# A change to a kernel

A Trainium2 kernel in raw Bass. Each change is traced through the code before it is run; then its result is given, and at the end why.

## The inputs

From the reference program:

~~~python
kernel_name = 'mk_flamingo_gated_d2_seqx_r4_698d0b'
~~~

The reference program's inputs, by name, type and shape:

~~~text
x: float32 [32, 112, 256]
ctx_768: float32 [32, 375, 192]
g_xattn: float32 [2]
g_ffn: float32 [2]
L0_xattn_Wq: float32 [256, 256]
L0_xattn_Wk: float32 [256, 192]
L0_xattn_Wv: float32 [256, 192]
L0_xattn_Wo: float32 [256, 256]
L0_xattn_bo: float32 [256]
L0_ffn_W: float32 [256, 256]
L0_ffn_b: float32 [256]
L0_ffn_lora_down: float32 [4, 100]
L0_ffn_lora_up: float32 [50, 4]
L0_ffn_down_aux: float32 [100, 256]
L0_ffn_up_aux: float32 [256, 50]
L1_xattn_Wq: float32 [256, 256]
L1_xattn_bq: float32 [256]
L1_xattn_Wk: float32 [192, 256]
L1_xattn_bk: float32 [256]
L1_xattn_Wv: float32 [192, 256]
L1_xattn_bv: float32 [256]
L1_ffn_W_qkv: float32 [256, 768]
L1_ffn_b_qkv: float32 [768]
L1_ffn_W_gate: float32 [256, 8]
L1_ffn_b_gate: float32 [8]
L1_ffn_W_experts: float32 [8, 256, 256]
L1_ffn_b_experts: float32 [8, 256]
~~~

## The kernel

This version passes the check below. Parts that the changes do not touch are left out, as marked.

~~~python
import math
from contextlib import ExitStack
import concourse.bass as bass
from concourse import mybir
F32 = mybir.dt.float32
F16 = mybir.dt.float16
U32 = mybir.dt.uint32
ALU = mybir.AluOpType
ACT = mybir.ActivationFunctionType
AX = mybir.AxisListType
P = 128
SX = 16.0
SW = 256.0
SM = 1024.0
STAGES = 5
SHIFT2 = math.log(16) * 4 * SX ** 2
EPS = 1e-5
DMA = 16
PEEL = 5
class Chain:
    def __init__(self, sem, steps, by=1):
        self.sem, self.steps, self.by = sem, steps.split(), by
    def after(self, step, b):
        return b * (self.by * len(self.steps)) + self.by * (self.steps.index(step) + 1)
def past(b):
    return not (isinstance(b, int) and b < 0)
def flamingo_kernel(nc, x, ctx_T, ctx_n, consts, consts16, k_init, gates, bias_rows, w_lin, lora_downT, down_aux, lora_upT, up_auxT,
                    w_l1v, w_l1qT, w_l1kT, b_l1q, w_qk, w_vg, b_stack, w_exp, b_exp, out):
    NB, LQ, D = x.shape
    _, LKP, NKC, DN = ctx_n.shape
    LK = LKP * NKC
    KD = D // P
    H0, HD0 = 4, D // 4
    H1, HD1 = 16, D // 16
    E = w_exp.shape[2]
    NG = 4
    with ExitStack() as ctx:
        def sb(name, shape, dt=F32):
            return ctx.enter_context(nc.sbuf_tensor(name, shape, dt))
        def pair(name, shape):
            return sb(name + "_hi", shape, F16), sb(name + "_lo", shape, F16)
        def chain(name, steps, by=1):
            return Chain(ctx.enter_context(nc.semaphore(name)), steps, by)
        def sem(name):
            return ctx.enter_context(nc.semaphore(name))
        quad = ctx.enter_context(nc.psum_tensor("quad", [P, 4, 512], F32))
        bankD, bankC, bankB, bankE = (ctx.enter_context(nc.psum_tensor(f"bank{n}", [P, 512], F32)) for n in "DCBE")
# ... lines 48 to 62 left out
        WQ, WK, WV, WO, WF = range(5)
# ... lines 64 to 68 left out
        RANK, UDIM = lora_upT.shape[0], up_auxT.shape[0]
# ... lines 70 to 74 left out
        NQK, NVG = 2 * D, D + E
        wqk, wvg = sb("wqk", [P, KD, NQK]), sb("wvg", [P, KD, NVG])
        wqk_hi, wqk_lo = pair("wqks", [P, KD, NQK])
        wvg_hi, wvg_lo = pair("wvgs", [P, KD, NVG])
        NST = DN + NQK + NVG
        stack_f = sb("stack_f", [2, NST])
        stack_h = sb("stack_h", [2, NST], F16)
        stack = sb("stack", [P, NST], F16)
        b_A = stack[:, 0:DN]
        b_qk = stack[:, DN:DN + NQK]
        b_vg = stack[:, DN + NQK:NST]
        wex = sb("wex", [P, KD, E, D])
        wex_hi, wex_lo = pair("wexs", [P, KD, E, D])
        bex = sb("bex", [P, D])
        bex16 = sb("bex16", [P, D], F16)
        ctf = sb("ctf", [P, KD, LK])
        kvA, kvB = sb("kvA", [P, 3, LK], F16), sb("kvB", [P, 3, LK], F16)
        kc0 = sb("kc0", [P, 2, LK], F16)
        kcA, kcB, kcm = (sb(n, [P, LK], F16) for n in ("kcA", "kcB", "kcm"))
        ctn = sb("ctn", [LKP, NKC, DN])
        k_hi, k_lo = pair("k", [P, KD, LK])
        v0 = sb("v0", [LKP, NKC, H0, HD0 + 1])
        xin, xg = sb("xin", [LQ, D]), sb("xg", [LQ, D])
        x1, x1g = sb("x1", [LQ, D]), sb("x1g", [LQ, D])
        x2, x2g = sb("x2", [LQ, D]), sb("x2g", [LQ, D])
        x3, acc, xout = sb("x3", [LQ, D]), sb("acc", [LQ, D]), sb("xout", [LQ, D])
        ln_st = [sb(f"ln{n}_st", [LQ, 6]) for n in range(4)]
        ln_mv = [sb(f"ln{n}_mv", [LQ, 2]) for n in range(4)]
        ln_ve = [sb(f"ln{n}_ve", [LQ, 1]) for n in range(4)]
        ln_rs = [sb(f"ln{n}_rs", [LQ, 1]) for n in range(4)]
        xn = [sb(f"xn{n}", [LQ, D]) for n in range(4)]
        xT = [pair(f"xT{n}", [P, KD, LQ]) for n in range(4)]
        q_hi, q_lo = pair("q", [P, KD, LQ])
        mx0, m0h = sb("mx0", [LQ, P]), sb("m0h", [P, LQ], F16)
        p0T = sb("p0T", [LKP, 2, NKC, 2, LQ])
        rec0, o0 = sb("rec0", [LQ, H0]), sb("o0", [LQ, D])
        oT_hi, oT_lo = pair("oT", [P, KD, LQ])
        qp_hi, qp_lo = pair("qp", [P, KD, LQ])
        mx1, m1h = sb("mx1", [LQ, 1]), sb("m1h", [P, LQ], F16)
        p1T = sb("p1T", [LKP, NKC, LQ])
        z = sb("z", [P, KD, LQ])
# ... lines 116 to 130 left out
        prep, prep_pe, prep_act, prep_pool = sem("prep_dve"), sem("prep_pe"), sem("prep_act"), sem("prep_pool")
        ct_in, cn_in, x_in = chain("ct_in", "c", DMA), chain("cn_in", "c", DMA), chain("x_in", "x", DMA)
# ... lines 133 to 135 left out
        ctT = [chain(f"ctT{n}", "hi lo") for n in range(2)]
        kps = chain("kps", "ps hi lo")
        vps = chain("vps", "ps copy")
# ... lines 139 to 168 left out
        def at(i):
            return [i - s if 0 <= i - s < NB else None for s in range(STAGES)]
        def iterations(eng, body):
            for i in range(PEEL):
                body(*at(i))
            with eng.Fori(PEEL, NB) as i:
                body(i, i - 1, i - 2, i - 3, i - 4)
            for i in range(NB, NB + STAGES - 1):
                body(*at(i))
        @block.sync
        def _(sp):
# ... lines 180 to 185 left out
            def load_ctx_T(b):
                if past(b - 1):
                    sp.wait_ge(ctT[0].sem, ctT[0].after("lo", b - 1))
                    sp.wait_ge(ctT[1].sem, ctT[1].after("lo", b - 1))
                sp.dma_start(ctf[:], ctx_T[b]).then_inc(ct_in.sem, DMA)
            def load_ctx_n(c):
                if past(c - 1):
                    sp.wait_ge(zs.sem, zs.after("ps", c - 1))
                sp.dma_start(ctn[:], ctx_n[c]).then_inc(cn_in.sem, DMA)
            def load_x(b):
                if past(b - 1):
                    sp.wait_ge(xg_s.sem, xg_s.after("sum", b - 1))
                    sp.wait_ge(ln[0].sem, ln[0].after("xn", b - 1))
                sp.dma_start(xin[:], x[b]).then_inc(x_in.sem, DMA)
            def copy_B_to_C(b):
                sp.wait_ge(copyAB.sem, copyAB.after("c", b))
                if past(b - 1):
                    sp.wait_ge(st1.sem, st1.after("ps", b - 1))
                sp.dma_start(kc0[:], kvB[:, 0:2, :]).then_inc(copyBC.sem, DMA)
                sp.dma_start(kcA[0:64, :], kvB[0:64, 2, :]).then_inc(copyBC.sem, DMA)
                sp.dma_start(kcA[64:P - 1, :], kvB[65:P, 2, :]).then_inc(copyBC.sem, DMA)
                sp.dma_start(kcB[0:64, :], kvB[0:64, 2, :]).then_inc(copyBC.sem, DMA)
                sp.dma_start(kcm[32:33, :], kvB[64:65, 2, :]).then_inc(copyBC.sem, DMA)
            def copy_A_to_B(a):
                sp.wait_ge(ctT[0].sem, ctT[0].after("lo", a))
                sp.wait_ge(ctT[1].sem, ctT[1].after("lo", a))
                if past(a - 1):
                    sp.wait_ge(copyBC.sem, copyBC.after("m", a - 1))
                sp.dma_start(kvB[:], kvA[:]).then_inc(copyAB.sem, DMA)
            def store(d):
                sp.wait_ge(fin.sem, fin.after("sum", d))
                sp.dma_start(out[d], xout[:]).then_inc(stored.sem, DMA)
# ... lines 218 to 228 left out
            def body(a, b, c, d, e, more):
                A, B, C, DD, EE = (v is not None for v in (a, b, c, d, e))
                if A: load_x(a)
                if C: load_ctx_n(c)
                if A and more: load_ctx_T(a + 1)
                if B: copy_B_to_C(b)
                if A: copy_A_to_B(a)
                if EE: store(e)
# ... lines 237 to 245 left out
        def _(pe):
            mm = pe.matmul
            def group(o, terms):
                for n, (w, m) in enumerate(terms):
                    last = mm(o, w, m, start=(n == 0), stop=(n == len(terms) - 1))
                return last
            def three(wh, wl, mh, ml):
                return [(wh, mh), (wh, ml), (wl, mh)]
# ... lines 254 to 265 left out
            pe.wait_ge(prep, PREP)
            pe.wait_ge(prep_pool, POOL_PREP)
            pe.wait_ge(loads[0], 7 * DMA)
            def kv_terms(w, cols, keys, stationary_w):
                wh, wl = lin_hi[:, w, :, cols], lin_lo[:, w, :, cols]
                xh, xl, xs = kvA[:, 0, keys], kvA[:, 1, keys], kvA[:, 2, keys]
                terms = [(wh[:, 0], xh), (wh[:, 0], xl), (wl[:, 0], xh), (wh[:, 1], xs), (wl[:, 1], xs)]
                return terms if stationary_w else [(m, w) for w, m in terms]
            def project_k(a):
                pe.wait_ge(ctT[0].sem, ctT[0].after("lo", a))
                pe.wait_ge(ctT[1].sem, ctT[1].after("lo", a))
                if past(a - 1):
                    pe.wait_ge(st0[0].sem, st0[0].after("exp", a - 1))
                for m in range(KD):
                    last = group(quad[:, m, 0:LK], kv_terms(WK, slice(m * P, (m + 1) * P), slice(0, LK), True))
                last.then_inc(kps.sem, 1)
            def project_v(a):
                if past(a - 1):
                    pe.wait_ge(st0[1].sem, st0[1].after("exp", a - 1))
                for c in range(NKC):
                    last = group(quad[0:LKP, 2 + c // 2, c % 2 * D:(c % 2 + 1) * D],
                                 kv_terms(WV, slice(0, D), slice(c * LKP, (c + 1) * LKP), False))
                last.then_inc(vps.sem, 1)
            def norm_T(n, b, bank, free, step, fb):
                pe.wait_ge(ln[n].sem, ln[n].after("xn", b))
                if past(fb):
                    pe.wait_ge(free.sem, free.after(step, fb))
                for c in range(KD):
                    last = pe.transpose(bank[:, c * LQ:(c + 1) * LQ], xn[n][:, c * P:(c + 1) * P], ident[0:LQ, 0:LQ])
                last.then_inc(xTs[n].sem, 1)
            def project_q(b):
                pe.wait_ge(xTs[0].sem, xTs[0].after("lo", b))
                h, l = xT[0]
                for m in range(KD):
                    cols = slice(m * P, (m + 1) * P)
                    last = group(bankB[:, m * LQ:(m + 1) * LQ], [t for c in range(KD) for t in three(
                        lin_hi[:, WQ, c, cols], lin_lo[:, WQ, c, cols], h[:, c, :], l[:, c, :])])
                last.then_inc(qs.sem, 1)
            def scores0(b):
                pe.wait_ge(qs.sem, qs.after("hi", b))
                pe.wait_ge(kps.sem, kps.after("lo", b))
                pe.wait_ge(vps.sem, vps.after("copy", b))
                if past(b - 3):
                    pe.wait_ge(st2[1].sem, st2[1].after("exp", b - 3))
                for h in range(H0):
                    r, c = slice(h % 2 * HD0, h % 2 * HD0 + HD0), h // 2
                    last = mm(quad[0:LQ, h, 0:LK], q_hi[r, c, :], k_hi[r, c, :], start=True, stop=True)
                    if h % 2:
                        last.then_inc(sh0[h // 2].sem, 1)
            def max0_T(b):
                pe.wait_ge(sh0[0].sem, sh0[0].after("max", b))
                pe.wait_ge(sh0[1].sem, sh0[1].after("max", b))
                pe.wait_ge(qs.sem, qs.after("lo", b))
                pe.transpose(bankB[:, 0:LQ], mx0[:], ident[0:LQ, 0:LQ]).then_inc(mt0.sem, 1)
# ... lines 320 to 332 left out
            def values0(b):
                pe.wait_ge(st0[0].sem, st0[0].after("exp", b))
                pe.wait_ge(st0[1].sem, st0[1].after("exp", b))
                for h in range(H0):
                    last = group(bankB[0:LQ, h * (HD0 + 1):(h + 1) * (HD0 + 1)],
                                 [(p0T[:, h % 2, c, h // 2, :], v0[:, c, h, :]) for c in range(NKC)])
                last.then_inc(pv0.sem, 1)
            def out0_T(b):
                pe.wait_ge(pv0.sem, pv0.after("norm", b))
                for c in range(KD):
                    last = pe.transpose(bankB[:, c * LQ:(c + 1) * LQ], o0[:, c * P:(c + 1) * P], ident[0:LQ, 0:LQ])
                last.then_inc(ot_s.sem, 1)
            def project_o(b):
                pe.wait_ge(ot_s.sem, ot_s.after("lo", b))
                group(bankB[0:LQ, 0:D], [t for c in range(KD) for t in three(
                    oT_hi[:, c, :], oT_lo[:, c, :], lin_hi[:, WO, c, :], lin_lo[:, WO, c, :])]).then_inc(wo_s.sem, 1)
            def ffn0(c_):
                pe.wait_ge(xTs[1].sem, xTs[1].after("lo", c_))
                h, l = xT[1]
                group(bankB[0:LQ, 0:D], [t for c in range(KD) for t in three(
                    h[:, c, :], l[:, c, :], lin_hi[:, WF, c, :], lin_lo[:, WF, c, :])]).then_inc(f0_s.sem, 1)
            def query_keys(c_):
                pe.wait_ge(xTs[2].sem, xTs[2].after("lo", c_))
                h, l = xT[2]
                for m in range(KD):
                    cols = slice(m * P, (m + 1) * P)
                    last = group(bankC[:, m * LQ:(m + 1) * LQ], [t for c in range(KD) for t in three(
                        A_hi[:, c, cols], A_lo[:, c, cols], h[:, c, :], l[:, c, :])] + [(b_A[:, cols], ones16)])
                last.then_inc(qps.sem, 1)
            def scores1(c_):
                pe.wait_ge(qps.sem, qps.after("lo", c_))
                pe.wait_ge(copyBC.sem, copyBC.after("m", c_))
                group(bankC[0:LQ, 0:LK], [(qp_hi[:, 0, :], kc0[:, 0, :]), (qp_hi[:, 1, :], kcA[:])]).then_inc(sh1.sem, 1)
            def max1_T(c_):
                pe.wait_ge(sh1.sem, sh1.after("max", c_))
                pe.transpose(bankC[0:1, 0:LQ], mx1[:], ident[0:LQ, 0:LQ]).then_inc(mt1.sem, 1)
            def scores1_T(c_):
                pe.wait_ge(mt1.sem, mt1.after("copy", c_))
                for c in range(NKC):
                    keys = slice(c * LKP, (c + 1) * LKP)
                    last = group(bankC[0:LKP, c * LQ:(c + 1) * LQ], [
                        (kc0[:, 0, keys], qp_hi[:, 0, :]), (kc0[:, 0, keys], qp_lo[:, 0, :]), (kc0[:, 1, keys], qp_hi[:, 0, :]),
                        (kcA[:, keys], qp_hi[:, 1, :]), (kcB[:, keys], qp_lo[:, 1, :]), (kcm[:, keys], m1h[:])])
                last.then_inc(st1.sem, 1)
            def sums1(c_):
                pe.wait_ge(st1.sem, st1.after("exp", c_))
                pe.wait_ge(cn_in.sem, cn_in.after("c", c_))
                for m in range(KD):
                    last = group(bankC[:, m * LQ:(m + 1) * LQ],
                                 [(ctn[:, c, m * P:(m + 1) * P], p1T[:, c, :]) for c in range(NKC)])
                last.then_inc(zs.sem, 1)
            def out1(c_):
                pe.wait_ge(zs.sem, zs.after("copy", c_))
                group(bankC[0:LQ, 0:D + 1], [(z[:, c, :], wv1[:, c, :]) for c in range(KD)]).then_inc(o1_s.sem, 1)
            def project_qk(d):
                pe.wait_ge(xTs[3].sem, xTs[3].after("lo", d))
                h, l = xT[3]
                for m in range(4):
                    cols = slice(m * P, (m + 1) * P)
                    last = group(bankD[:, m * LQ:(m + 1) * LQ], [t for c in range(KD) for t in three(
                        wqk_hi[:, c, cols], wqk_lo[:, c, cols], h[:, c, :], l[:, c, :])] + [(b_qk[:, cols], ones16)])
                last.then_inc(qk_s.sem, 1)
            def project_vg(d):
                pe.wait_ge(xTs[3].sem, xTs[3].after("lo", d))
                if past(d - 1):
                    pe.wait_ge(moe[NG - 1].sem, moe[NG - 1].after("odd", d - 1))
                h, l = xT[3]
                group(bankE[0:LQ, 0:NVG], [t for c in range(KD) for t in three(
                    h[:, c, :], l[:, c, :], wvg_hi[:, c, :], wvg_lo[:, c, :])] + [(ones16, b_vg)]).then_inc(vg_s.sem, 1)
            def scores2(d, a, b):
                pe.wait_ge(qk_s.sem, qk_s.after("khi", d))
                if a is not None:
                    pe.wait_ge(kps.sem, kps.after("lo", a))
                    pe.wait_ge(vps.sem, vps.after("copy", a))
                elif b is not None:
                    pe.wait_ge(st0[0].sem, st0[0].after("exp", b))
# ... lines 409 to 417 left out
            def max2_T(d):
                pe.wait_ge(sh2.sem, sh2.after("max_b", d))
                pe.wait_ge(acc_s.sem, acc_s.after("sum", d))
                pe.transpose(bankD[:, 0:LQ], mx2[:], ident[0:LQ, 0:LQ]).then_inc(mt2.sem, 1)
# ... lines 422 to 435 left out
            def experts(j, d):
                if j == 0:
                    pe.wait_ge(vg_s.sem, vg_s.after("exp", d))
                else:
                    pe.wait_ge(moe[j - 1].sem, moe[j - 1].after("odd", d))
                h, l = xT[3]
                cols = slice(2 * j, 2 * j + 2)
                group(bankE[0:LQ, 0:2 * D], [t for c in range(KD) for t in three(
                    h[:, c, :], l[:, c, :], wex_hi[:, c, cols].rearrange("p e n -> p (e n)"),
                    wex_lo[:, c, cols].rearrange("p e n -> p (e n)"))]).then_inc(moe[j].sem, 1)
            def values2(d):
                pe.wait_ge(st2[0].sem, st2[0].after("lo", d))
                pe.wait_ge(st2[1].sem, st2[1].after("lo", d))
                pe.wait_ge(vg_s.sem, vg_s.after("lo", d))
                pe.wait_ge(mt2.sem, mt2.after("copy", d))
                for h in range(H1):
                    c, n, s = h // 8, h % 8 // 2, h % 2
                    last = group(bankD[:, h * (HD1 + 1):(h + 1) * (HD1 + 1)], three(
                        p2_hi[:, n, 2 * c + s, :], p2_lo[:, n, 2 * c + s, :], v2_hi[:, h, :], v2_lo[:, h, :]))
                last.then_inc(pv2.sem, 1)
            def combine_T(d):
                pe.wait_ge(gate_s.sem, gate_s.after("bias", d))
                pe.wait_ge(qk_s.sem, qk_s.after("klo", d))
                pe.transpose(bankD[:, 0:LQ], cgb[:], ident[0:LQ, 0:LQ]).then_inc(cT_s.sem, 1)
            def expert_bias(d):
                pe.wait_ge(cT_s.sem, cT_s.after("copy", d))
                mm(bankD[0:LQ, 0:D], cT[:], bex16[:], start=True, stop=True).then_inc(cb_s.sem, 1)
            def body(a, b, c, d, e):
                A, B, C, DD, EE = (v is not None for v in (a, b, c, d, e))
                if EE: values2(e)
                if B: norm_T(0, b, bankB, f0_s, "x2", b - 1)
                if DD: norm_T(3, d, bankD, pv2, "norm", d - 1)
                if B: project_q(b)
                if DD: project_qk(d)
                if B: scores0(b)
                if DD: project_vg(d)
                if C: norm_T(2, c, bankC, o1_s, "x3", c - 1)
                if DD: experts(0, d)
                if B: max0_T(b)
                if C: query_keys(c)
                if B: scores0_T(0, b)
                if B: scores0_T(1, b)
                if C: scores1(c)
                if DD: experts(1, d)
                if A: project_k(a)
                if C: max1_T(c)
                if DD: combine_T(d)
                if DD: expert_bias(d)
                if A: project_v(a)
                if C: scores1_T(c)
                if B: values0(b)
                if C: sums1(c)
                if B: out0_T(b)
                if DD: scores2(d, a, b)
                if DD: experts(2, d)
                if DD: max2_T(d)
                if C: out1(c)
                if DD: scores2_T(d)
                if B: project_o(b)
                if B: norm_T(1, b, bankB, wo_s, "x1", b)
                if B: ffn0(b)
                if DD: experts(3, d)
            iterations(pe, body)
        @block.scalar
        def _(act):
            act.wait_ge(loads[0], 7 * DMA)
            act.activation(th[:], gate_in[:], ACT.Tanh).then_inc(prep_act, 1)
            def hi(ch, step, b, dst, src, scale, free, fstep, fb):
                act.wait_ge(ch.sem, ch.after(step, b))
                if past(fb):
                    act.wait_ge(free.sem, free.after(fstep, fb))
                act.activation(dst, src, ACT.Copy, scale=scale).then_inc(ch.sem, 1)
            def cols(bank, k, w, rows=P):
                return bank[0:rows, 0:k * w].rearrange("p (k w) -> p k w", k=k)
            def keys_hi(a):
                hi(kps, "ps", a, k_hi[:], quad[:, 0:2, 0:LK], 1 / SW, st0[1], "ps", a - 1)
            def values_copy(a):
                hi(vps, "ps", a, v0[:].rearrange("p c h e -> p (c h) e")[:, :, 0:HD0],
                   quad[0:LKP, 2:4, :].rearrange("p n (w e) -> p (n w) e", e=HD0)[:, 0:NKC * H0, :], 1 / (SX * SW), pv0, "ps",
                   a - 1)
            def max0_copy(b):
                hi(mt0, "ps", b, m0h[:], bankB[:, 0:LQ], 1 / SM, st0[1], "ps", b - 1)
            def exp0(g, b):
                act.wait_ge(st0[g].sem, st0[g].after("ps", b))
                if past(b - 1):
                    act.wait_ge(pv0.sem, pv0.after("ps", b - 1))
                cs = (slice(0, 2), slice(2, 3))[g]
                w = (4, 2)[g] * LQ
                act.activation(p0T[:, :, cs].rearrange("p r c j q -> p r (c j q)"), quad[0:LKP, 2 * g:2 * g + 2, 0:w],
                               ACT.Exp, scale=HD0 ** -0.5 / SX ** 2).then_inc(st0[g].sem, 1)
            def out0_hi(b):
                hi(ot_s, "ps", b, oT_hi[:], cols(bankB, KD, LQ), SX, wo_s, "ps", b - 1)
            def qp_first(c):
                act.wait_ge(qps.sem, qps.after("ps", c))
                if past(c - 1):
                    act.wait_ge(st1.sem, st1.after("ps", c - 1))
                act.activation(m1h[32:33, :], bankC[0:1, LQ:2 * LQ], ACT.Copy, scale=1 / SW).then_inc(qps.sem, 1)
            def max1_copy(c):
                hi(mt1, "ps", c, m1h[0:1, :], bankC[0:1, 0:LQ], 1 / SM, st1, "ps", c - 1)
            def exp1(c):
                act.wait_ge(st1.sem, st1.after("ps", c))
                if past(c - 1):
                    act.wait_ge(zs.sem, zs.after("ps", c - 1))
                act.activation(p1T[:], cols(bankC, NKC, LQ, LKP), ACT.Exp, scale=SX ** -2).then_inc(st1.sem, 1)
            def sums1_copy(c):
                hi(zs, "ps", c, z[:], cols(bankC, KD, LQ), 1.0, o1_s, "ps", c - 1)
            def qk_hi(d):
                act.wait_ge(qk_s.sem, qk_s.after("ps", d))
                if past(d - 1):
                    act.wait_ge(st2[0].sem, st2[0].after("ps", d - 1))
                for s in range(2):
                    last = act.activation(q2_hi[:, :, s, :], cols(bankD, KD, LQ), ACT.Identity, scale=parity[:, s:s + 1])
                last.then_inc(qk_s.sem, 1)
                act.activation(k2_hi[:], bankD[:, 2 * LQ:4 * LQ].rearrange("p (k w) -> p k w", k=KD), ACT.Copy,
                               scale=1 / SW).then_inc(qk_s.sem, 1)
            def v2_copy(d):
                act.wait_ge(vg_s.sem, vg_s.after("ps", d))
                if past(d - 1):
                    act.wait_ge(pv2.sem, pv2.after("ps", d - 1))
                act.activation(v2_hi[:, :, 0:HD1], bankE[0:LQ, 0:D].rearrange("p (h e) -> p h e", h=H1), ACT.Copy,
                               scale=1 / SW).then_inc(vg_s.sem, 1)
            def gate_exp(d):
                act.wait_ge(vg_s.sem, vg_s.after("negmax", d))
                if past(d - 1):
                    act.wait_ge(gate_s.sem, gate_s.after("recip", d - 1))
                act.activation(eg[:], bankE[0:LQ, D:D + E], ACT.Exp, bias=ng[:], scale=1 / (SX * SW), accum_out=sg[:])\
                    .then_inc(vg_s.sem, 1)
            def max2_copy(d):
                hi(mt2, "ps", d, m2h[:], bankD[:, 0:LQ], 1 / SM, st2[0], "ps", d - 1)
            def exp2(g, d):
                act.wait_ge(st2[0].sem, st2[0].after("ps", d))
                if past(d - 1):
                    act.wait_ge(pv2.sem, pv2.after("ps", d - 1))
                ps = quad[0:LQ, 2 * g:2 * g + 2, 0:4 * LQ].rearrange("p n (i q) -> p n i q", i=4)
                act.activation(p2_hi[:, 2 * g:2 * g + 2, :, 0:LQ], ps, ACT.Exp, scale=HD1 ** -0.5 / SX ** 2)\
                    .then_inc(st2[g].sem, 1)
                act.activation(p2T[:, 2 * g:2 * g + 2].rearrange("p n i q -> p n (i q)"),
                               quad[0:LQ, 2 * g:2 * g + 2, 0:4 * LQ], ACT.Exp, scale=HD1 ** -0.5 / SX ** 2)\
                    .then_inc(st2[g].sem, 1)
            def weigh_experts(j, d):
                act.wait_ge(moe[j].sem, moe[j].after("ps", d))
                act.wait_ge(gate_s.sem, gate_s.after("scaled", d))
                for n in range(2):
                    e = 2 * j + n
                    if past(d - 1):
                        act.wait_ge(moe_sum[j].sem, moe_sum[j].after("odd", d - 1))
                    act.activation(part[:, e, :], bankE[0:LQ, n * D:(n + 1) * D], ACT.Identity, scale=cgS[:, e:e + 1])\
                        .then_inc(moe[j].sem, 1)
            def xT_hi(n, b, bank, free, fstep):
                hi(xTs[n], "ps", b, xT[n][0][:], cols(bank, KD, LQ), SX, free, fstep, b - 1)
            def body(a, b, c, d, e):
                A, B, C, DD, EE = (v is not None for v in (a, b, c, d, e))
                if B: xT_hi(0, b, bankB, qs, "ps")
                if DD: xT_hi(3, d, bankD, moe[NG - 1], "ps")
                if B: hi(qs, "ps", b, q_hi[:], cols(bankB, KD, LQ), 1 / SW, st0[1], "ps", b - 1)
                if DD: qk_hi(d)
                if DD: v2_copy(d)
                if C: xT_hi(2, c, bankC, qps, "ps")
                if DD: gate_exp(d)
                if B: max0_copy(b)
                if C: qp_first(c)
                if C: hi(qps, "first", c, qp_hi[:], cols(bankC, KD, LQ), 1 / SW, st1, "ps", c - 1)
                if DD: weigh_experts(0, d)
                if B: exp0(0, b)
                if B: exp0(1, b)
                if C: max1_copy(c)
                if DD: weigh_experts(1, d)
                if A: keys_hi(a)
                if C: exp1(c)
                if A: values_copy(a)
                if C: sums1_copy(c)
                if B: out0_hi(b)
                if DD: max2_copy(d)
                if DD: weigh_experts(2, d)
                if B: xT_hi(1, b, bankB, f0_s, "ps")
                if DD: exp2(0, d)
                if DD: exp2(1, d)
                if DD: weigh_experts(3, d)
            iterations(act, body)
        @block.vector
        def _(dve):
            ts, stt, tt = dve.tensor_scalar, dve.scalar_tensor_tensor, dve.tensor_tensor
            done = [0]
            def prepared(ins):
                ins.then_inc(prep, 1)
                done[0] += 1
                dve.wait_ge(prep, done[0])
            def split_w(dh, dl, src, scale=SW):
                prepared(ts(dh, src, scale, None, ALU.mult))
                prepared(stt(dl, src, scale, dh, ALU.mult, ALU.subtract))
# ... lines 626 to 638 left out
            dve.wait_ge(loads[0], 7 * DMA)
            dve.wait_ge(prep_pool, POOL_PREP)
            prepared(ts(stack_f[:], stack_f[:], SW, None, ALU.mult))
            prepared(dve.tensor_copy(stack_h[:], stack_f[:]))
# ... lines 643 to 650 left out
            for n, s in enumerate((1 / (SX * SW), 1 / (SX * SW), 1.0, 1 / (SX * SW), 1.0)):
                prepared(ts(gsc[:, n:n + 1], th[:, min(n, 3):min(n, 3) + 1], s, None, ALU.mult))
            for n in range(3):
                prepared(ts(gbrow[:, n, :], brow[:, n, :], th[:, n:n + 1], None, ALU.mult))
            assert done[0] == PREP, done[0]
            def cols(bank, k, w, rows=P):
                return bank[0:rows, 0:k * w].rearrange("p (k w) -> p k w", k=k)
            def lo(ch, b, dst, src, scale, dst_hi, free, fstep, fb):
                dve.wait_ge(ch.sem, ch.after("hi", b))
                if past(fb):
                    dve.wait_ge(free.sem, free.after(fstep, fb))
                stt(dst, src, scale, dst_hi, ALU.mult, ALU.subtract).then_inc(ch.sem, 1)
            def stats(n, src, ready, step, b):
                dve.wait_ge(ready.sem, ready.after(step, b))
                if past(b - 1):
                    dve.wait_ge(ln[n].sem, ln[n].after("mean_var", b - 1))
                dve.bn_stats(ln_st[n][:], src[:]).then_inc(ln[n].sem, 1)
            def mean_var(n, b):
                dve.wait_ge(ln[n].sem, ln[n].after("stats", b))
                dve.nop(nofuse=True)
                dve.bn_aggr(ln_mv[n][:], ln_st[n][:]).then_inc(ln[n].sem, 1)
            def normalise(n, src, b):
                dve.wait_ge(ln[n].sem, ln[n].after("rstd", b))
                if past(b - 1):
                    dve.wait_ge(xTs[n].sem, xTs[n].after("ps", b - 1))
                ts(xn[n][:], src[:], ln_mv[n][:, 0:1], ln_rs[n][:], ALU.subtract, ALU.mult).then_inc(ln[n].sem, 1)
            def ctxT_lo(n, a):
                r = (slice(0, P), slice(64, P))[n]
                dve.wait_ge(ct_in.sem, ct_in.after("c", a))
                if past(a - 1):
                    dve.wait_ge(copyAB.sem, copyAB.after("c", a - 1))
                lo(ctT[n], a, kvA[r, 1 + n, :], ctf[r, n, :], SX, kvA[r, 2 * n, :], vps, "ps", a - 1)
            def keys_lo(a):
                lo(kps, a, k_lo[:], quad[:, 0:2, 0:LK], 1 / SW, k_hi[:], st0[1], "ps", a - 1)
            def max0(g, b):
                dve.wait_ge(sh0[g].sem, sh0[g].after("ps", b))
                if past(b - 1):
                    dve.wait_ge(mt0.sem, mt0.after("ps", b - 1))
                dve.tensor_reduce(mx0[:].rearrange("p (r j) -> p r j", r=2)[:, :, g], quad[0:LQ, 2 * g:2 * g + 2, 0:LK],
                                  AX.X, ALU.max).then_inc(sh0[g].sem, 1)
            def norm0(b):
                pv = bankB[0:LQ, 0:H0 * (HD0 + 1)].rearrange("p (h e) -> p h e", h=H0)
                dve.wait_ge(pv0.sem, pv0.after("ps", b))
                dve.reciprocal(rec0[:].rearrange("p (h o) -> p h o", o=1), pv[:, :, HD0:HD0 + 1]).then_inc(pv0.sem, 1)
                dve.wait_ge(pv0.sem, pv0.after("recip", b))
                if past(b - 1):
                    dve.wait_ge(ot_s.sem, ot_s.after("ps", b - 1))
                tt(o0[:].rearrange("p (h e) -> p h e", h=H0), pv[:, :, 0:HD0],
                   rec0[:].rearrange("p (h o) -> p h o", o=1).broadcast_to([LQ, H0, HD0]), ALU.mult).then_inc(pv0.sem, 1)
            def out0_lo(b):
                lo(ot_s, b, oT_lo[:], cols(bankB, KD, LQ), SX, oT_hi[:], wo_s, "ps", b - 1)
            def residual(ch, step, b, dst, bank, gate, base, base_s, frees):
                dve.wait_ge(ch.sem, ch.after("gated" if ch is o1_s else "ps", b))
                dve.wait_ge(base_s.sem, base_s.after("sum", b))
                for f, fs in frees:
                    if past(b - 1):
                        dve.wait_ge(f.sem, f.after(fs, b - 1))
                stt(dst[:], bank[0:LQ, 0:D], gate, base[:], ALU.mult, ALU.add).then_inc(ch.sem, 1)
            def max1(c):
                dve.wait_ge(sh1.sem, sh1.after("ps", c))
                if past(c - 1):
                    dve.wait_ge(mt1.sem, mt1.after("ps", c - 1))
                dve.tensor_reduce(mx1[:], bankC[0:LQ, 0:LK], AX.X, ALU.max).then_inc(sh1.sem, 1)
            def recip1(c):
                dve.wait_ge(o1_s.sem, o1_s.after("ps", c))
                dve.reciprocal(rr1[:], bankC[0:LQ, D:D + 1]).then_inc(o1_s.sem, 1)
                dve.wait_ge(o1_s.sem, o1_s.after("recip", c))
                ts(gr1[:], rr1[:], gsc[:, 2:3], None, ALU.mult).then_inc(o1_s.sem, 1)
            def qk_lo(d):
                dve.wait_ge(qk_s.sem, qk_s.after("khi", d))
                if past(d - 1):
                    dve.wait_ge(st2[0].sem, st2[0].after("ps", d - 1))
                for s in range(2):
                    last = stt(q2_lo[:, :, s, :], cols(bankD, KD, LQ), parity[:, s:s + 1], q2_hi[:, :, s, :], ALU.mult,
                               ALU.subtract)
                last.then_inc(qk_s.sem, 1)
                stt(k2_lo[:], bankD[:, 2 * LQ:4 * LQ].rearrange("p (k w) -> p k w", k=KD), 1 / SW, k2_hi[:], ALU.mult,
                    ALU.subtract).then_inc(qk_s.sem, 1)
            def v2_lower(d):
                dve.wait_ge(vg_s.sem, vg_s.after("v", d))
                if past(d - 1):
                    dve.wait_ge(pv2.sem, pv2.after("ps", d - 1))
                stt(v2_lo[:, :, 0:HD1], bankE[0:LQ, 0:D].rearrange("p (h e) -> p h e", h=H1), 1 / SW, v2_hi[:, :, 0:HD1],
                    ALU.mult, ALU.subtract).then_inc(vg_s.sem, 1)
            def probs2_lo(g, d):
                dve.wait_ge(st2[g].sem, st2[g].after("exp", d))
                if past(d - 1):
                    dve.wait_ge(pv2.sem, pv2.after("ps", d - 1))
                tt(p2_lo[:, 2 * g:2 * g + 2, :, 0:LQ].rearrange("p n i q -> p (n i) q"),
                   p2T[:, 2 * g:2 * g + 2].rearrange("p n i q -> p (n i) q"),
                   p2_hi[:, 2 * g:2 * g + 2, :, 0:LQ].rearrange("p n i q -> p (n i) q"), ALU.subtract).then_inc(st2[g].sem, 1)
            def gate_negmax(d):
                dve.wait_ge(vg_s.sem, vg_s.after("lo", d))
                if past(d - 1):
                    dve.wait_ge(vg_s.sem, vg_s.after("negmax", d - 1))
                dve.tensor_reduce(mg[:], bankE[0:LQ, D:D + E], AX.X, ALU.max).then_inc(vg_s.sem, 1)
                dve.wait_ge(vg_s.sem, vg_s.after("max", d))
                if past(d - 1):
                    dve.wait_ge(vg_s.sem, vg_s.after("exp", d - 1))
                ts(ng[:], mg[:], -1 / (SX * SW), None, ALU.mult).then_inc(vg_s.sem, 1)
            def gate_max(d):
                dve.wait_ge(vg_s.sem, vg_s.after("exp", d))
                if past(d - 1):
                    dve.wait_ge(gate_s.sem, gate_s.after("pick1", d - 1))
                dve.nop(nofuse=True)
                dve.max(top[:], eg[:]).then_inc(gate_s.sem, 1)
            def gate_index(d):
                dve.wait_ge(gate_s.sem, gate_s.after("top", d))
                dve.nop(nofuse=True)
                dve.max_index(topi[:], top[:], eg[:]).then_inc(gate_s.sem, 1)
            def gate_indexf(d):
                dve.wait_ge(gate_s.sem, gate_s.after("index", d))
                dve.tensor_copy(topf[:], topi[:, 0:2]).then_inc(gate_s.sem, 1)
            def gate_pick(d):
                dve.wait_ge(gate_s.sem, gate_s.after("indexf", d))
                if past(d - 1):
                    dve.wait_ge(gate_s.sem, gate_s.after("comb", d - 1))
                ts(pick0[:], iota, topf[:, 0:1], top[:, 0:1], ALU.is_equal, ALU.mult).then_inc(gate_s.sem, 1)
                ts(pick1[:], iota, topf[:, 1:2], top[:, 1:2], ALU.is_equal, ALU.mult).then_inc(gate_s.sem, 1)
            def gate_combine(d):
                dve.wait_ge(gate_s.sem, gate_s.after("pick1", d))
                if past(d - 1):
                    dve.wait_ge(gate_s.sem, gate_s.after("scaled", d - 1))
                tt(comb[:], pick0[:], pick1[:], ALU.add).then_inc(gate_s.sem, 1)
                dve.reciprocal(rsg[:], sg[:]).then_inc(gate_s.sem, 1)
            def gate_weights(d):
                dve.wait_ge(gate_s.sem, gate_s.after("recip", d))
                if past(d - 1):
                    dve.wait_ge(cT_s.sem, cT_s.after("ps", d - 1))
                ts(cgb[:].rearrange("p (t w) -> p t w", w=32)[:, 0:3, 0:E],
                   comb[:].rearrange("p (t e) -> p t e", t=1).broadcast_to([LQ, 3, E]), rsg[:], gsc[:, 4:5], ALU.mult, ALU.mult).then_inc(gate_s.sem, 1)
            def gate_scaled(d):
                dve.wait_ge(gate_s.sem, gate_s.after("bias", d))
                if past(d - 1):
                    dve.wait_ge(moe[NG - 1].sem, moe[NG - 1].after("odd", d - 1))
                ts(cgS[:], cgb[:, 0:E], 1 / (SX * SW), None, ALU.mult).then_inc(gate_s.sem, 1)
            def max2(d):
                dve.wait_ge(sh2.sem, sh2.after("ps", d))
                if past(d - 1):
                    dve.wait_ge(mt2.sem, mt2.after("ps", d - 1))
                for g in range(2):
                    dve.tensor_reduce(mx2[:].rearrange("p (n w) -> p n w", n=4)[:, 2 * g:2 * g + 2, 0:4],
                                      quad[0:LQ, 2 * g:2 * g + 2, 0:4 * LQ].rearrange("p n (i k) -> p n i k", i=4),
                                      AX.X, ALU.max).then_inc(sh2.sem, 1)
            def norm2(d):
                pv = bankD[0:LQ, 0:H1 * (HD1 + 1)].rearrange("p (h e) -> p h e", h=H1)
                dve.wait_ge(pv2.sem, pv2.after("ps", d))
                dve.reciprocal(rec2[:].rearrange("p (h o) -> p h o", o=1), pv[:, :, HD1:HD1 + 1]).then_inc(pv2.sem, 1)
                dve.wait_ge(pv2.sem, pv2.after("recip", d))
                ts(rec2[:], rec2[:], gsc[:, 4:5], None, ALU.mult).then_inc(pv2.sem, 1)
                dve.wait_ge(pv2.sem, pv2.after("gated", d))
                if past(d - 1):
                    dve.wait_ge(fin.sem, fin.after("sum", d - 1))
                tt(o2[:].rearrange("p (h e) -> p h e", h=H1), pv[:, :, 0:HD1],
                   rec2[:].rearrange("p (h o) -> p h o", o=1).broadcast_to([LQ, H1, HD1]), ALU.mult)\
                    .then_inc(pv2.sem, 1)
            def combine_copy(d):
                dve.wait_ge(cT_s.sem, cT_s.after("ps", d))
                if past(d - 1):
                    dve.wait_ge(cb_s.sem, cb_s.after("ps", d - 1))
                dve.tensor_copy(cT[:], bankD[:, 0:LQ]).then_inc(cT_s.sem, 1)
                dve.wait_ge(cT_s.sem, cT_s.after("hi", d))
                stt(cT[32:32 + E, :], bankD[32:32 + E, 0:LQ], 1.0, cT[32:32 + E, :], ALU.mult, ALU.subtract).then_inc(cT_s.sem, 1)
            def start_sum(d):
                dve.wait_ge(cb_s.sem, cb_s.after("ps", d))
                dve.wait_ge(o1_s.sem, o1_s.after("x3", d))
                if past(d - 1):
                    dve.wait_ge(fin.sem, fin.after("sum", d - 1))
                tt(acc[:], bankD[0:LQ, 0:D], x3[:], ALU.add).then_inc(acc_s.sem, 1)
            def xT_lo(n, b, bank, free, fstep):
                lo(xTs[n], b, xT[n][1][:], cols(bank, KD, LQ), SX, xT[n][0][:], free, fstep, b - 1)
            def body(a, b, c, d, e):
                A, B, C, DD, EE = (v is not None for v in (a, b, c, d, e))
                if EE: norm2(e)
                if DD: normalise(3, x3, d)
                if B: normalise(0, xin, b)
                if C: normalise(2, x2, c)
                if B: xT_lo(0, b, bankB, qs, "ps")
                if DD: xT_lo(3, d, bankD, moe[NG - 1], "ps")
                if B: lo(qs, b, q_lo[:], cols(bankB, KD, LQ), 1 / SW, q_hi[:], st0[1], "ps", b - 1)
                if B: max0(0, b)
                if B: max0(1, b)
                if DD: qk_lo(d)
                if DD: v2_lower(d)
                if DD: gate_negmax(d)
                if A: ctxT_lo(0, a)
                if A: ctxT_lo(1, a)
                if C: xT_lo(2, c, bankC, qps, "ps")
                if DD: gate_max(d)
                if DD: gate_index(d)
                if DD: gate_indexf(d)
                if A: stats(0, xin, x_in, "x", a)
                if DD: gate_pick(d)
                if C: lo(qps, c, qp_lo[:], cols(bankC, KD, LQ), 1 / SW, qp_hi[:], st1, "ps", c - 1)
                if DD: gate_combine(d)
                if DD: gate_weights(d)
                if DD: gate_scaled(d)
                if C: max1(c)
                if DD: combine_copy(d)
                if DD: start_sum(d)
                if A: mean_var(0, a)
                if A: keys_lo(a)
                if B: norm0(b)
                if B: out0_lo(b)
                if DD: max2(d)
                if C: recip1(c)
                if C: residual(o1_s, "x3", c, x3, bankC, gr1[:, 0:1], x2g, x2g_s, [(ln[3], "xn"), (acc_s, "sum")])
                if C: stats(3, x3, o1_s, "x3", c)
                if C: mean_var(3, c)
                if B: residual(wo_s, "x1", b, x1, bankB, gsc[:, 0:1], xg, xg_s, [(ln[1], "xn"), (x1g_s, "sum")])
                if B: stats(1, x1, wo_s, "x1", b)
                if B: mean_var(1, b)
                if B: normalise(1, x1, b)
                if B: xT_lo(1, b, bankB, f0_s, "ps")
                if B: residual(f0_s, "x2", b, x2, bankB, gsc[:, 1:2], x1g, x1g_s, [(ln[2], "xn"), (x2g_s, "sum")])
                if B: stats(2, x2, f0_s, "x2", b)
                if B: mean_var(2, b)
                if DD: probs2_lo(0, d)
                if DD: probs2_lo(1, d)
            iterations(dve, body)
        @block.gpsimd
        def _(pool):
            pool.memset(stack[:], 0.0).then_inc(prep_pool, 1)
            pool.memset(mx0[:], 0.0).then_inc(prep_pool, 1)
            pool.memset(mx2[:], 0.0).then_inc(prep_pool, 1)
            pool.memset(m1h[:], 0.0).then_inc(prep_pool, 1)
            pool.memset(cgb[:], 0.0).then_inc(prep_pool, 1)
            pool.memset(v0[:, :, :, HD0:HD0 + 1], 1.0).then_inc(prep_pool, 1)
            pool.memset(v2_hi[:, :, HD1:HD1 + 1], SX).then_inc(prep_pool, 1)
            pool.memset(v2_lo[:, :, HD1:HD1 + 1], 0.0).then_inc(prep_pool, 1)
            pool.memset(p2_hi[:], 0.0).then_inc(prep_pool, 1)
            pool.memset(p2_lo[:], 0.0).then_inc(prep_pool, 1)
            pool.wait_ge(prep_pool, 3)
            pool.memset(mx2[:].rearrange("p (n w) -> p n w", n=4)[:, :, 4:5], -SHIFT2).then_inc(prep_pool, 1)
            pool.wait_ge(prep, PREP)
            def rstd(n, b):
                pool.wait_ge(ln[n].sem, ln[n].after("mean_var", b))
                pool.nop(nofuse=True)
                pool.tensor_scalar(ln_ve[n][:], ln_mv[n][:, 1:2], EPS, None, ALU.add).then_inc(ln[n].sem, 1)
                pool.wait_ge(ln[n].sem, ln[n].after("var_eps", b))
                pool.tensor_tensor(ln_rs[n][:], ln_ve[n][:], minus_half, ALU.pow).then_inc(ln[n].sem, 1)
            def add_bias(dst, src, n, ch, b, ready, step, free, fstep):
                pool.wait_ge(ready.sem, ready.after(step, b))
                if past(b - 1):
                    pool.wait_ge(free.sem, free.after(fstep, b - 1))
                pool.tensor_tensor(dst[:], src[:], gbrow[:, n, :], ALU.add).then_inc(ch.sem, 1)
            def ctxT_hi(n, a):
                pool.wait_ge(ct_in.sem, ct_in.after("c", a))
                if past(a - 1):
                    pool.wait_ge(copyAB.sem, copyAB.after("c", a - 1))
                    pool.wait_ge(vps.sem, vps.after("ps", a - 1))
                pool.nop(nofuse=True)
                pool.tensor_scalar(kvA[:, 2 * n, :], ctf[:, n, :], SX, 0.0, ALU.mult, ALU.add).then_inc(ctT[n].sem, 1)
            def add_experts(j, d):
                before = acc_s if j == 0 else moe_sum[j - 1]
                pool.wait_ge(before.sem, before.after("sum" if j == 0 else "odd", d))
                for n, step in enumerate(("even", "odd")):
                    if n:
                        pool.wait_ge(moe_sum[j].sem, moe_sum[j].after("even", d))
                    pool.wait_ge(moe[j].sem, moe[j].after(step, d))
                    pool.tensor_tensor(acc[:], part[:, 2 * j + n, :], acc[:], ALU.add).then_inc(moe_sum[j].sem, 1)
            def finish(d):
                pool.wait_ge(pv2.sem, pv2.after("norm", d))
                pool.wait_ge(moe_sum[NG - 1].sem, moe_sum[NG - 1].after("odd", d))
                if past(d - 1):
                    pool.wait_ge(stored.sem, stored.after("c", d - 1))
                pool.tensor_tensor(xout[:], o2[:], acc[:], ALU.add).then_inc(fin.sem, 1)
            def body(a, b, c, d, e):
                A, B, C, DD, EE = (v is not None for v in (a, b, c, d, e))
                if EE: finish(e)
                if B: add_bias(xg, xin, 0, xg_s, b, x_in, "x", wo_s, "x1")
                if C: add_bias(x2g, x2, 2, x2g_s, c, f0_s, "x2", o1_s, "x3")
                if A: ctxT_hi(0, a)
                if A: ctxT_hi(1, a)
                if A: rstd(0, a)
                if DD: add_experts(0, d)
                if DD: add_experts(1, d)
                if DD: add_experts(2, d)
                if C: rstd(3, c)
                if B: rstd(1, b)
                if B: add_bias(x1g, x1, 1, x1g_s, b, wo_s, "x1", f0_s, "x2")
                if B: rstd(2, b)
                if DD: add_experts(3, d)
            iterations(pool, body)
PREP = 29
POOL_PREP = 11
_OUT = ((32, 112, 256), "float32")
def kernel(x, ctx_768, g_xattn, g_ffn, L0_xattn_Wq, L0_xattn_Wk, L0_xattn_Wv, L0_xattn_Wo, L0_xattn_bo, L0_ffn_W,
           L0_ffn_b, L0_ffn_lora_down, L0_ffn_lora_up, L0_ffn_down_aux, L0_ffn_up_aux, L1_xattn_Wq, L1_xattn_bq,
           L1_xattn_Wk, L1_xattn_bk, L1_xattn_Wv, L1_xattn_bv, L1_ffn_W_qkv, L1_ffn_b_qkv, L1_ffn_W_gate,
           L1_ffn_b_gate, L1_ffn_W_experts, L1_ffn_b_experts):
    import numpy as np
    import concourse.bacc as bacc
    from concourse.bass_utils import run_bass_kernel_spmd
    f = lambda a: np.ascontiguousarray(np.asarray(a))
    B, LQ, D = x.shape
    LK, DK = ctx_768.shape[1:]
    T = 128
    def rows(w):
        return w.reshape(-1, T, w.shape[1]).transpose(1, 0, 2)
    def dup(w):
        return rows(np.concatenate([w[:DK], w[T:DK]], axis=0))
    ctx = np.asarray(ctx_768)
    ctx_T = np.concatenate([ctx, ctx[:, :, T:DK]], axis=2).transpose(0, 2, 1).reshape(B, 2, T, LK).transpose(0, 2, 1, 3)
    ctx_n = np.zeros((B, LK, 2 * T), np.float32)
    ctx_n[:, :, :DK] = ctx
    ctx_n[:, :, DK] = 1.0
    ctx_n = ctx_n.reshape(B, 3, LK // 3, 2 * T).transpose(0, 2, 1, 3)
    E = L1_ffn_W_gate.shape[1]
    consts = np.zeros((T, T + 4 + E), np.float32)
# ... lines 961 to 966 left out
    LKP = LK // 3
# ... lines 968 to 1013 left out
    args = {n: nc.dram_tensor("in_" + n, v.shape, mybir.dt.from_np(v.dtype), kind="ExternalInput").ap()
            for n, v in arrays.items()}
    out = nc.dram_tensor("out_x", _OUT[0], F32, kind="ExternalOutput").ap()
# ... lines 1017 to 1020 left out
~~~

## The check

Each version is built for the chip and then run in the instruction-level simulator with its race detector on. The run must end, and the outputs must be finite and agree with the reference within bounds. A version can fail by a data race, a semaphore race, a deadlock, NaN or inf, wrong values, a read of memory that it has not written, or a refusal by the build. The simulator fills memory that was never written with NaN and refuses most reads of bytes that still belong to an earlier tile.

## Change 1, to the kernel above

~~~diff
--- before.py
+++ after.py
@@ -89,6 +89,7 @@
         bex16 = sb("bex16", [P, D], F16)
         ctf = sb("ctf", [P, KD, LK])
         kvA, kvB = sb("kvA", [P, 3, LK], F16), sb("kvB", [P, 3, LK], F16)
+        kvs = sb("kvs", [P, LK], F16)
         kc0 = sb("kc0", [P, 2, LK], F16)
         kcA, kcB, kcm = (sb(n, [P, LK], F16) for n in ("kcA", "kcB", "kcm"))
         ctn = sb("ctn", [LKP, NKC, DN])
@@ -500,6 +501,7 @@
         def _(act):
             act.wait_ge(loads[0], 7 * DMA)
             act.activation(th[:], gate_in[:], ACT.Tanh).then_inc(prep_act, 1)
+            act.wait_ge(prep_pool, POOL_PREP)
             def hi(ch, step, b, dst, src, scale, free, fstep, fb):
                 act.wait_ge(ch.sem, ch.after(step, b))
                 if past(fb):
@@ -507,6 +509,11 @@
                 act.activation(dst, src, ACT.Copy, scale=scale).then_inc(ch.sem, 1)
             def cols(bank, k, w, rows=P):
                 return bank[0:rows, 0:k * w].rearrange("p (k w) -> p k w", k=k)
+            def ctxT_hi(a):
+                act.wait_ge(ct_in.sem, ct_in.after("c", a))
+                if past(a - 1):
+                    act.wait_ge(ctT[1].sem, ctT[1].after("lo", a - 1))
+                act.activation(kvs[64:P, :], ctf[64:P, 1, :], ACT.Copy, scale=SX).then_inc(ctT[1].sem, 1)
             def keys_hi(a):
                 hi(kps, "ps", a, k_hi[:], quad[:, 0:2, 0:LK], 1 / SW, st0[1], "ps", a - 1)
             def values_copy(a):
@@ -594,6 +601,7 @@
                 if DD: gate_exp(d)
                 if B: max0_copy(b)
                 if C: qp_first(c)
+                if A: ctxT_hi(a)
                 if C: hi(qps, "first", c, qp_hi[:], cols(bankC, KD, LQ), 1 / SW, st1, "ps", c - 1)
                 if DD: weigh_experts(0, d)
                 if B: exp0(0, b)
@@ -675,11 +683,10 @@
                     dve.wait_ge(xTs[n].sem, xTs[n].after("ps", b - 1))
                 ts(xn[n][:], src[:], ln_mv[n][:, 0:1], ln_rs[n][:], ALU.subtract, ALU.mult).then_inc(ln[n].sem, 1)
             def ctxT_lo(n, a):
-                r = (slice(0, P), slice(64, P))[n]
                 dve.wait_ge(ct_in.sem, ct_in.after("c", a))
                 if past(a - 1):
                     dve.wait_ge(copyAB.sem, copyAB.after("c", a - 1))
-                lo(ctT[n], a, kvA[r, 1 + n, :], ctf[r, n, :], SX, kvA[r, 2 * n, :], vps, "ps", a - 1)
+                lo(ctT[n], a, kvA[:, 1 + n, :], ctf[:, n, :], SX, (kvA[:, 0, :], kvs[:])[n], vps, "ps", a - 1)
             def keys_lo(a):
                 lo(kps, a, k_lo[:], quad[:, 0:2, 0:LK], 1 / SW, k_hi[:], st0[1], "ps", a - 1)
             def max0(g, b):
@@ -872,6 +879,7 @@
         def _(pool):
             pool.memset(stack[:], 0.0).then_inc(prep_pool, 1)
             pool.memset(mx0[:], 0.0).then_inc(prep_pool, 1)
+            pool.memset(kvs[:], 0.0).then_inc(prep_pool, 1)
             pool.memset(mx2[:], 0.0).then_inc(prep_pool, 1)
             pool.memset(m1h[:], 0.0).then_inc(prep_pool, 1)
             pool.memset(cgb[:], 0.0).then_inc(prep_pool, 1)
@@ -880,7 +888,7 @@
             pool.memset(v2_lo[:, :, HD1:HD1 + 1], 0.0).then_inc(prep_pool, 1)
             pool.memset(p2_hi[:], 0.0).then_inc(prep_pool, 1)
             pool.memset(p2_lo[:], 0.0).then_inc(prep_pool, 1)
-            pool.wait_ge(prep_pool, 3)
+            pool.wait_ge(prep_pool, 4)
             pool.memset(mx2[:].rearrange("p (n w) -> p n w", n=4)[:, :, 4:5], -SHIFT2).then_inc(prep_pool, 1)
             pool.wait_ge(prep, PREP)
             def rstd(n, b):
@@ -894,13 +902,13 @@
                 if past(b - 1):
                     pool.wait_ge(free.sem, free.after(fstep, b - 1))
                 pool.tensor_tensor(dst[:], src[:], gbrow[:, n, :], ALU.add).then_inc(ch.sem, 1)
-            def ctxT_hi(n, a):
+            def ctxT_hi(a):
                 pool.wait_ge(ct_in.sem, ct_in.after("c", a))
                 if past(a - 1):
                     pool.wait_ge(copyAB.sem, copyAB.after("c", a - 1))
                     pool.wait_ge(vps.sem, vps.after("ps", a - 1))
                 pool.nop(nofuse=True)
-                pool.tensor_scalar(kvA[:, 2 * n, :], ctf[:, n, :], SX, 0.0, ALU.mult, ALU.add).then_inc(ctT[n].sem, 1)
+                pool.tensor_scalar(kvA[:, 0, :], ctf[:, 0, :], SX, 0.0, ALU.mult, ALU.add).then_inc(ctT[0].sem, 1)
             def add_experts(j, d):
                 before = acc_s if j == 0 else moe_sum[j - 1]
                 pool.wait_ge(before.sem, before.after("sum" if j == 0 else "odd", d))
@@ -920,8 +928,7 @@
                 if EE: finish(e)
                 if B: add_bias(xg, xin, 0, xg_s, b, x_in, "x", wo_s, "x1")
                 if C: add_bias(x2g, x2, 2, x2g_s, c, f0_s, "x2", o1_s, "x3")
-                if A: ctxT_hi(0, a)
-                if A: ctxT_hi(1, a)
+                if A: ctxT_hi(a)
                 if A: rstd(0, a)
                 if DD: add_experts(0, d)
                 if DD: add_experts(1, d)
@@ -933,7 +940,7 @@
                 if DD: add_experts(3, d)
             iterations(pool, body)
 PREP = 29
-POOL_PREP = 11
+POOL_PREP = 12
 _OUT = ((32, 112, 256), "float32")
 def kernel(x, ctx_768, g_xattn, g_ffn, L0_xattn_Wq, L0_xattn_Wk, L0_xattn_Wv, L0_xattn_Wo, L0_xattn_bo, L0_ffn_W,
            L0_ffn_b, L0_ffn_lora_down, L0_ffn_lora_up, L0_ffn_down_aux, L0_ffn_up_aux, L1_xattn_Wq, L1_xattn_bq,
~~~

### Trace

1. The hunks in order.
   - An SBUF tensor `kvs` [P, LK] F16 is added.
   - ACT waits for `prep_pool` at `POOL_PREP` after the Tanh.
   - ACT gains `ctxT_hi(a)`, which reads `ctf[64:P, 1, :]`, writes `kvs[64:P, :]` and increments `ctT[1]`.
   - ACT's body calls it between `qp_first(c)` and the `hi(qps, "first", c, ...)` line.
   - DVE's `ctxT_lo` loses the slice `r` and covers all 128 partitions. For n=1 it subtracts `kvs[:]` in place of part of `kvA[:, 2, :]`.
   - Pool gains a memset of `kvs` in third place.
   - Pool's inner wait goes from 3 to 4.
   - Pool's `ctxT_hi` loses its argument n and handles only `kvA[:, 0, :]` and `ctT[0]`.
   - Pool's body makes one call in place of two.
   - `POOL_PREP` goes from 11 to 12.

2. Preparation counts. Pool's memsets now run stack, mx0, kvs, mx2, m1h, cgb, v0, v2_hi, v2_lo, p2_hi, p2_lo, then the shift columns of mx2. That is 12 increments, which matches `POOL_PREP = 12`. `mx2` is the fourth, so `pool.wait_ge(prep_pool, 4)` still covers the whole-tile memset before the column overwrite. Could ACT's new wait close a cycle? The 12 memsets precede `pool.wait_ge(prep, PREP)` and depend on nothing from ACT. The Tanh is issued before the wait. No cycle there.

3. Values. Before, Pool wrote `kvA[:, 2, :]` on all rows as fp16(16·ctf), and DVE replaced rows 64..127 with the remainder. Now DVE writes 16·ctf − kvs. Rows 0..63 of `kvs` stay 0 from the memset, so the result is 16·ctf rounded to fp16, the same high part. Rows 64..127 subtract the rounded value that ACT wrote, which gives the same remainder. ACT computes in fp32 and writes F16 to SBUF from SBUF, both legal. All of `kvs` is written before its first read: rows 0..63 by the memset, on which DVE waits through `dve.wait_ge(prep_pool, POOL_PREP)`, and rows 64..127 by ACT, on which DVE waits through `ctT[1]` "hi".

4. Overwrites. Is `kvs` safe from ACT's next write? ACT waits on `ctT[1].after("lo", a - 1)`, which is the increment of DVE's read of `kvs`. Is `ctf` safe? `load_ctx_T(a + 1)` waits on "lo" of a on both chains, and ACT's read ends in "hi" before that "lo". Is `kvA[:, 2, :]` safe from DVE's full-width write? `ctxT_lo` waits on `copyAB` "c" of a-1, and `lo` waits on `vps` "ps" of a-1. The latter follows the key projection on PE, whose matmuls complete in program order by the Trainium skill's TensorE page. These waits now stand on DVE itself, so the removed Pool call takes no needed order with it.

5. Counts on `ctT[1]`: hi of a brings it to 2a+1 and lo of a to 2a+2. ACT's "hi" waits for 2a and DVE's "lo" waits for 2a+1, so the increments alternate strictly. Each wait value is reached by one increment.

6. Queue positions next, since "hi" for n=1 has moved from Pool to ACT. Pool's old calls stood after `finish` and two `add_bias` calls. ACT's new call stands behind, among others, `if C: qp_first(c)`. DVE's consumer, `if A: ctxT_lo(1, a)`, stands before `if C: xT_lo(2, c, bankC, qps, "ps")`. Does anything ahead of the call on ACT depend on something behind the consumer on DVE?

7. Trips 0 and 1. With i=0 only a=0 is live: ACT runs `ctxT_hi(0)` after `ct_in` "c", `ctT[1]` becomes 1, and DVE's lo brings it to 2. With i=1, a=1 and b=0. Ahead of the call, ACT runs `xT_hi(0, 0)`, the `qs` high part and `max0_copy(0)`. These need DVE's `normalise(0)`, `xT_lo(0)`, `lo(qs...)` and both `max0` calls, all ahead of `ctxT_lo` on DVE. So `ctT[1]` reaches 4. Nothing on these trips blocks the new call.

8. Trip i=2: a=2, b=1, c=0, d absent. ACT passes `xT_hi(2, 0)` and `max0_copy(1)`, then reaches `qp_first(0)`: `act.wait_ge(qps.sem, qps.after("ps", c))`. The "ps" increment comes from PE's `query_keys(0)`, which starts with `pe.wait_ge(xTs[2].sem, xTs[2].after("lo", c_))`. That "lo" is DVE's `xT_lo(2, 0, ...)`.

9. On DVE in the same trip, `ctxT_lo(1, 2)` comes before `xT_lo(2, 0, ...)`. Through `lo` it executes `dve.wait_ge(ch.sem, ch.after("hi", b))`, which needs `ctT[1]` at 5. The value is 4. The only line that raises it to 5 is ACT's `ctxT_hi(2)`, queued behind `qp_first(0)`.

10. Can any leg be met otherwise? The `qps` chain's declaration is left out. In the printed lines, though, its increments come from `query_keys`, `qp_first`, the `hi` after it and the `lo` on DVE, and all but the first follow `query_keys`. `xTs[2]` is raised by `norm_T`, `xT_hi` and `xT_lo`, the last being the "lo". Pool no longer touches `ctT[1]`. The Trainium skill's PSUM page gives ScalarE and VectorE strict FIFO queues, so neither later instruction can pass the blocked one. The loop is closed: ACT waits on PE, PE on DVE, DVE on ACT.

11. The remaining engines. SP's `copy_A_to_B(2)` waits on `ctT[1]` lo of 2 and stops too. `project_k(2)` is never reached, since PE is stuck in `query_keys(0)`. The left-out parts of the kernel, `scores0_T`, `scores2` and `scores2_T` are not relied on.

12. Weighing. Data, overwrites, counts and operand legality all close by the lines quoted. The cycle of steps 8 and 9 arises on the first trip that has both a and c, at i=2 in the peeled part, whatever the timing. No earlier fault is found, so a deadlock is forecast there.

Verdict before the run: it deadlocks (chance of passing: 3 in 100).

### Result

The version deadlocked.

~~~text
DeadlockException: Deadlock detected!
simulate(): machine quiescent with 41 timeline(s) still parked — deadlock:
  core 0 I-104: parked on SemWait { wait: SyncWait { sync_type: semaphore, id: 117, ant_name: Some("ctT1"), wait_mode: sem_ge_imm, wait_value: Some(6), wait_reg: None }, receive_overhead_ns: 0 }
  core 0 I-2759: parked on SemWait { wait: SyncWait { sync_type: semaphore, id: 142, ant_name: Some("qps"), wait_mode: sem_ge_imm, wait_value: Some(1), wait_reg: None }, receive_overhead_ns: 8 }
  core 0 I-3525: parked on SemWait { wait: SyncWait { sync_type: semaphore, id: 117, ant_name: Some("ctT1"), wait_mode: sem_ge_imm, wait_value: Some(5), wait_reg: None }, receive_overhead_ns: 11 }
  core 0 I-4611: parked on SemWait { wait: SyncWait { sync_type: semaphore, id: 120, ant_name: Some("ln0"), wait_mode: sem_ge_imm, wait_value: Some(12), wait_reg: None }, receive_overhead_ns: 8 }
  core 0 I-491: parked on SemWait { wait: SyncWait { sync_type: semaphore, id: 126, ant_name: Some("xT2s"), wait_mode: sem_ge_imm, wait_value: Some(3), wait_reg: None }, receive_overhead_ns: 29 }
[cut]
~~~

## Trying a fix

Steps 8 to 10 found this: in the cut message, I-2759 fits `qp_first(0)` (`qps` 1), I-491 `query_keys(0)` (`xT2s` 3), I-3525 `ctxT_lo(1, 2)` (`ctT1` 5). The repair must put ACT's `ctxT_hi` ahead of `qp_first`; this leaves DVE's order alone.

~~~diff
--- before.py
+++ after.py
@@ -601,6 +601,6 @@
                 if DD: gate_exp(d)
                 if B: max0_copy(b)
+                if A: ctxT_hi(a)
                 if C: qp_first(c)
-                if A: ctxT_hi(a)
                 if C: hi(qps, "first", c, qp_hi[:], cols(bankC, KD, LQ), 1 / SW, st1, "ps", c - 1)
                 if DD: weigh_experts(0, d)
~~~

Ahead of the moved call stand ACT steps through `max0_copy(b)`. Their same-trip DVE inputs end at `gate_negmax(d)`, before `ctxT_lo`; PE issues `max0_T(b)` before `query_keys(c)`. So `ctT1` reaches 5, then 6, and `xT_lo(2, 0)` can run. Waits and counts are unchanged, and `kvs` is still guarded by the previous "lo". The remaining risk is a race or another ordering fault that the early deadlock hid, perhaps through left-out lines; it weighs little. Chance of passing: 93 in 100.

The patched version passed the check.

The patched version passed, so the deadlock is gone and no race or second fault showed in the simulator; it was not run on a chip. The swap cures the fault and keeps the whole change. It gives up one freedom: `qp_first(c)` now stands behind ACT's `ct_in` wait. "The repair must put" is too strong: by the printed lines, DVE's `xT_lo(2, c, ...)` ahead of `ctxT_lo(1, a)` would also open the cycle.

## Why change 1 failed

The rule comes from the code together with the Trainium skill's PSUM page: ScalarE and VectorE queues are strict FIFO, so a blocked wait holds everything behind it. A chip would hang too, since the same in-order queues wait on each other. In the first kernel Pool gave this increment from its own queue, so ACT's wait in `qp_first` held nothing that DVE needed before `xT_lo(2, c, bankC, qps, "ps")`.

The trace in hindsight. The forecast was right. Steps 8 and 9 decided it, and step 5's counts give the two values of `ctT1` for a=2. Step 11 is wrong in one detail that does not bear on the cycle, where it says that SP stops in `copy_A_to_B(2)`: SP's body runs `if A and more: load_ctx_T(a + 1)` ahead of `copy_A_to_B(a)`, so SP stops first in `load_ctx_T(3)`, which waits for the same value, unless the left-out lines make `more` false on that trip. Step 10 noted that the `qps` declaration is left out; the message's value agrees with "ps" as its first increment. The result also bears out step 7: the parked values belong to a=2 and c=0, so the new call was not blocked on the first two trips. The patched version supports steps 3 and 4 on values and overwrites in the simulator.

To carry over. When a producer moves to another engine's in-order queue, check each wait ahead of its new place: none may need, directly or through another engine, work that the consumer's queue holds behind the consumer. Check this on every kind of trip, peeled or steady; here it first fails on the first trip where both stages are live.
